# A change to a kernel

A Trainium2 kernel in raw Bass. Each change is traced through the code before it is run; then its result is given, and at the end why.

## The inputs

From the reference program:

~~~python
kernel_name = 'mk_decoder_postln_d1_seqx_r4_542f23'
~~~

The reference program's inputs, by name, type and shape:

~~~text
x: float32 [8, 512, 256]
ctx_1024: float32 [8, 512, 256]
L0_attn_Wqkv: float32 [256, 768]
L0_attn_Wout: float32 [256, 256]
L0_xattn_w_q: float32 [256, 256]
L0_xattn_b_q: float32 [256]
L0_xattn_w_k: float32 [256, 256]
L0_xattn_b_k: float32 [256]
L0_xattn_w_v: float32 [256, 256]
L0_xattn_b_v: float32 [256]
L0_xattn_w_o: float32 [256, 256]
L0_xattn_b_o: float32 [256]
L0_ffn_gate_w: float32 [8, 256]
L0_ffn_we_gate: float32 [8, 256, 256]
L0_ffn_we_up: float32 [8, 256, 256]
L0_ffn_we_down: float32 [8, 256, 256]
L0_ffn_ws_gate: float32 [512, 256]
L0_ffn_ws_up: float32 [512, 256]
L0_ffn_ws_down: float32 [256, 512]
~~~

## The kernel

This version passes the check below. Parts that the changes do not touch are left out, as marked.

~~~python
import concourse.bass as bass
from concourse import mybir
from contextlib import ExitStack
import numpy as np
F32 = mybir.dt.float32
F32R = mybir.dt.float32r
ALU = mybir.AluOpType
ACT = mybir.ActivationFunctionType
AX = mybir.AxisListType
P = 128
B, T, D = 8, 512, 256
H, HD = 16, 16
TT = T // P
FC = D // P
# ... lines 15 to 60 left out
def attention_phase(nc, x, xT, cT, w_att, tables, b_cols, bo_rows, x2, hbm_self, hbm_ck, hbm_cq, slots_x, sums):
    with ExitStack() as ctx:
        def sb(name, shape, dt=F32):
            return ctx.enter_context(nc.sbuf_tensor(name, shape, dt))
        def sem(name):
            return ctx.enter_context(nc.semaphore(name))
# ... lines 67 to 77 left out
        on = sb("on", [P, TT, D])
# ... lines 79 to 246 left out
        def _(pool):
# ... lines 248 to 261 left out
            def half(h, k):
                for s in range(STEPS):
                    for kind, n, b in tasks(h, s, k):
                        if kind in ("q", "k"):
# ... lines 266 to 270 left out
                            nc.gpsimd.tensor_tensor(cosq[:, c, :], cosq[:, c, :], rot[:, c, :], ALU.add) \
# ... lines 272 to 279 left out
                        if kind in ("w0", "w1"):
                            a, at = int(kind[1]), slice(2 * n, 2 * n + 2)
                            pool.wait_ge(mv_done[a], b * TT + 2 * n + 2)
                            nc.gpsimd.tensor_tensor(rstd[:, at, :], mv[:, at, 1:2], eps[:, at, :], ALU.add) \
# ... lines 284 to 287 left out
                        if kind == "x1b":
                            pool.wait_ge(ln_done[SELF], b * TT + TT)
                            wait_done(pool, read["w1"], "w1", b - 1, 1)
                            for t in range(TT):
                                nc.gpsimd.tensor_tensor(x1b[:, t, :], x1[:, t, :], bo[:, :], ALU.add) \
# ... lines 293 to 394 left out
        def _(dve):
# ... lines 396 to 402 left out
            def split_lo(kind, b, n, out, high, bias=None, value=None):
                value = bank(kind, n) if value is None else value
                dve.wait_ge(hi_done[kind], upto(kind, b, n))
                if bias is None:
                    ins = nc.vector.tensor_tensor(out, value, high.bitcast(F32), ALU.subtract)
                else:
                    ins = nc.vector.scalar_tensor_tensor(out=out, in0=value, scalar=bias, in1=high.bitcast(F32),
                                                         op0=ALU.add, op1=ALU.subtract)
# ... lines 411 to 421 left out
            def task(kind, n, b):
# ... lines 423 to 462 left out
                if kind in ("w0", "w1"):
# ... lines 464 to 476 left out
                    nc.vector.tensor_tensor(res[:, at, :], bank(kind, n).rearrange("p (t n) -> p t n", t=2),
                                            (x1b if a else xin)[:, at, :], ALU.add).then_inc(read[kind], 1)
# ... lines 479 to 586 left out
                (a, b), g, c = inst, s // TT, s % TT
                h, n = HG * g + j, HG * s + j
                if n >= NSC:
                    pe.wait_ge(exp_done[a], b * NMAX + n - NSC + 1)
                elif before:
                    pe.wait_ge(exp_done[before[0]], before[1] * NMAX + NMAX)
                if c == 0 and j == 0:
                    pe.wait_ge(mrow_in[a][g % 2], b * 64 + (g // 2) * 32 + 32)
                nc.tensor.matmul(ps_sc[:, n % NSC, :], qk[:, 1, h, P * c:P * c + P], qk[:, 0, h, :],
                                 start=True, stop=True).then_inc(st_done[a], 1)
            def head_outputs(inst, before, s):
                (a, b), g, c = inst, s // TT, s % TT
                pe.wait_ge(exp_done[a], b * NMAX + HG * s + HG)
                if s == 0:
                    v = "cv" if a else "v"
                    pe.wait_ge(read[v], upto(v, b, 1))
                if c == 0:
                    if g:
                        pe.wait_ge(oev_done[a], b * NG + g)
                    elif before:
                        pe.wait_ge(oev_done[before[0]], before[1] * NG + NG)
                for j in range(HG):
                    ins = nc.tensor.matmul(ps_out[32 * j:32 * j + 32, :], va[:, a, c, HG * g + j, :],
                                           prob[:, s % 2, j, :], start=(c == 0), stop=(c == TT - 1),
                                           tile_position=(0, 32 * j))
                ins.then_inc(pv_done[a], 1)
            def half(h, k):
                cur, nxt, prv = instances(h, k)
                if h == FIRST and isinstance(k, int) and k == 0:
                    pe.wait_ge(w_ready, 5)
                for s in range(STEPS):
                    ahead = [(inst, prv if inst is cur else cur or prv, n) for inst, n in maxima_of(s, cur, nxt)]
                    for j in range(HG):
                        if j == PV_AT:
                            if s == 0 and unfinished(h, k):
                                head_outputs(prv, None, STEPS - 1)
                            if s and cur:
                                head_outputs(cur, prv, s - 1)
                        if cur:
                            scores(cur, prv, s, j)
                        if ahead:
                            scores_max(*ahead[j])
                        if j == JOB_AT:
                            for kind, n, b in tasks(h, s, k):
                                if kind in job_done:
                                    job(kind, n, b, k)
            every_period(pe, half)
NE = 8
NSHARED = 2
EXPERTS = list(range(NE, NE + NSHARED)) + list(range(NE))
NX = len(EXPERTS)
I = 256
IC = I // P
CAP = -(-5 * B * T * 2 // (4 * NE))
PLACES = NE * CAP
CH = 256
CT = CH // P
NCH = CAP // CH
CHUNKS = NE * NCH
CLEAR = PLACES // (B * P)
assert CAP % CH == 0 and NE % 2 == 0 and NCH >= 4
BF16 = mybir.dt.bfloat16
U32 = mybir.dt.uint32
ROUTE_STEPS = 29
SELECTED = 16
CHOSEN = 19
TOKENS = B * T
ROW_W, ROW_N = D, D + NE
ROW = D + 2 * NE
PICKS = 3
KEPT = NCH
HELD = 3
EARLY = 2
JOBS = [(i, 0) for i in range(B)] + [(i, 1) for i in range(B - EARLY, B)] + [(i, 1) for i in range(B - EARLY)]
LATE = B + EARLY
MARGIN = 4
SPARE_P = 32
SPARE_A = CAP // (B * SPARE_P)
def moe_phase(nc, x2, slots_x, sums, w_moe, w_gate, index, numbers, out):
    with ExitStack() as ctx:
        def sb(name, shape, dt=F32):
            return ctx.enter_context(nc.sbuf_tensor(name, shape, dt))
        def sem(name):
            return ctx.enter_context(nc.semaphore(name))
        w1 = sb("we1", [P, 2, 3, FC, I], F32R)
        wraw = sb("weraw", [P, 2, 3, FC, I])
        wg = sb("wg", [P, 2, FC, NE], F32R)
        wgraw = sb("wgraw", [P, FC, NE])
        ident = sb("ident2", [P, P])
        before = sb("before", [P, P], BF16)
        ones = sb("ones", [P, P], BF16)
        idx = sb("idx", [P, 2, TT, NE])
        mhalf = sb("mhalf2", [P, TT, 1])
        mone = sb("mone", [P, TT, 1])
        eps = sb("eps2", [P, TT, 1])
        warm = sb("warm", [P, 2, B])
        xin = sb("x2in", [P, HELD, TT, ROW])
        tok = sb("tok", [P, TT, 1])
        spare = sb("spare", [P, NCH, CT, 1])
        xf = sb("x2f", [P, B, 2, FC, T], F32R)
        sg = sb("sg", [P, 2, T])
        h = sb("h", [P, 2, T])
        hf = sb("hf", [P, 2, 2, IC, T], F32R)
        ym = sb("ym", [P, MARGIN, TT, D])
        st6 = sb("st62", [P, 2, TT, 6])
        mv = sb("mv2", [P, 2, TT, 2])
        rstd = sb("rstd2", [P, 2, TT, 1])
        shift = sb("shift", [P, 2, TT, 1])
        r4 = sb("r4", [P, 8, TT, 1])
        r32 = sb("r32", [P, 9, TT, NE])
        choice = sb("choice", [P, 2, TT, NE])
        prod = sb("prod", [P, 2, TT, NE])
        place2 = sb("place2", [P, 2, TT])
        scat = sb("scat", [P, HELD, 2, TT], U32)
        sel = sb("sel", [P, TT + 1, NE], BF16)
        carry = sb("carry", [P, 1, NE])
        xs = sb("xs", [P, NCH, CT, ROW])
        cw = sb("cw", [P, KEPT, CT, 1])
        extra = sb("extra", [P, CT, 1])
        dest = sb("dest", [P, KEPT, CT], U32)
        ys = sb("ys", [P, NCH, CT, D])
        with nc.sbuf_tensor("we", [P, 3, 2, 3, FC, I], F32R) as shared_room:
            w0, w2, w3 = (shared_room[:, k, :, :, :, :] for k in range(3))
        weights = (w0, w1[:, :, :, :, :], w2, w3)
        sums_room = sb("totals", [P, 9, TT, D])
        def total(n):
            return sums_room[:, n, :, :]
        ps_gu = ctx.enter_context(nc.psum_tensor("ps_gu", [P, 4, T], F32))
        ps_dn = ctx.enter_context(nc.psum_tensor("ps_dn", [P, 2, T], F32))
        ps_t = ctx.enter_context(nc.psum_tensor("ps_t", [P, 2, T], F32))
        logits = ps_t[:, 1, 0:TT * NE].rearrange("p (t e) -> p t e", t=TT)
        counts = ps_t[:, 1, P:P + (TT + 1) * NE].rearrange("p (t e) -> p t e", e=NE)
        w_in = [sem("w_in0"), sem("w_in1")]
        wg_in, idx_in = sem("wg_in"), sem("idx_in")
        w_hi, w_lo, consts, ready = sem("we_hi"), sem("we_lo"), sem("consts2"), sem("ready")
        x_in = [sem(f"x2_in{q}") for q in range(HELD)]
        xt_done, xhi_done, xlo_done = sem("xt2_done"), sem("xhi_done"), sem("xlo_done")
        logits_done, shift_done, exp_done, step_done, cnt_done = (
            sem("logits_done"), sem("shift_done"), sem("rexp_done"), sem("step_done"), sem("cnt_done"))
        gu_done, silu_done, h_done, hhi_done, hlo_done = (
            sem("gu_done"), sem("silu_done"), sem("h_done"), sem("hhi_done"), sem("hlo_done"))
        dn_done, ym_done = sem("dn_done"), sem("ym_done")
        sums_out = [sem("sums_out0"), sem("sums_out1")]
        scattered = [sem(f"scattered{q}") for q in range(HELD)]
        xs_in = [sem(f"xs_in{c}") for c in range(NCH)]
        picked = sem("picked")
        added = [sem(f"added{c}") for c in range(NCH)]
        even_in = [sem(f"even_in{s}") for s in range(3)]
        odd_in = [sem(f"odd_in{n}") for n in range(HELD)]
        both_done, total_done, moments_done, rstd_done, norm_done = (
            sem("both_done"), sem("total_done"), sem("moments_done"), sem("rstd2d"), sem("norm_done"))
        out_done = sem("out_done")
        TURNS, NJ = B * FC, len(JOBS)
        PER_BLOCK = 16 * 2 * TT
        block = ctx.enter_context(nc.Block())
        def after(eng, s, value):
            if not (isinstance(value, int) and value <= 0):
                eng.wait_ge(s, value)
        def by_pairs(eng, count, body, unit=1):
            def pair(k):
                for j in range(2 * unit):
                    body(k, j)
            pair(0)
            if count > 4 * unit:
                with eng.Fori(1, count // (2 * unit) - 1) as k:
                    pair(k)
            pair(count // (2 * unit) - 1)
# ... lines 754 to 757 left out
        def of_job(j, c):
            return 2 * j + c + 1 + (CHUNKS if j >= LATE else 0)
        def of_chunk(g):
            return 2 * LATE + g + 1
        def gu_of_job(j, k):
            return 4 * j + k + 1 + (2 * CHUNKS if j >= LATE else 0)
        def gu_of_chunk(g, k):
            return 4 * LATE + 2 * g + k + 1
        def out_of_job(j, pair):
            return 2 * j + pair + 1 + (CT * CHUNKS if j >= LATE else 0)
        def out_of_chunk(g, t):
            return 2 * LATE + CT * g + t + 1
# ... lines 770 to 779 left out
        def _(sp):
            def load_block(i):
                sp.dma_start(xin[:, i % HELD, :, 0:D], odd_rows[i]).then_inc(x_in[i % HELD], 16)
# ... lines 783 to 795 left out
            for i in range(B):
                sp.wait_ge(ym_done, out_of_job(i, 1))
                sp.dma_start(even_rows[i], ym[:, i % MARGIN, :, :]).then_inc(sums_out[i % 2], 16)
                if i + HELD < B:
                    sp.wait_ge(scattered[i % HELD], PER_BLOCK * (i // HELD + 1))
                    load_block(i + HELD)
# ... lines 802 to 806 left out
            for i in range(B - HELD, B):
                sp.wait_ge(scattered[i % HELD], PER_BLOCK * (i // HELD + 1))
# ... lines 809 to 824 left out
            def load_odd(n):
                sp.dma_start(xin[:, n % HELD, :, 0:D], odd_rows[JOBS[B + n][0]]).then_inc(odd_in[n % HELD], 16)
            for c in range(NCH):
                sp.wait_ge(added[c], 16 * CT * (NE - 1))
            sp.wait_ge(dn_done, of_chunk(CHUNKS - NCH - 1))
# ... lines 830 to 833 left out
            for n in range(HELD):
# ... lines 835 to 837 left out
            for n in range(B):
                if n + HELD < B:
                    sp.wait_ge(both_done, n + 1)
                    load_odd(n + HELD)
# ... lines 842 to 849 left out
        def _(pool):
# ... lines 851 to 864 left out
            for i in range(B):
                q = i % HELD
# ... lines 867 to 869 left out
                        nc.gpsimd.indirect_dma_start(
                            rows_x, bass.IndirectOffsetOnAxis(ap=scat[:, q, c, t:t + 1], axis=0), xin[:, q, t, :],
                            None, bounds_check=PLACES - 1, oob_is_err=False).then_inc(scattered[q], 16)
            def add(kk, j):
                g, c, e = chunk_of(kk, j), j % NCH, 2 * kk + j // NCH
                if c == 0 and is_chunk(g - 2 * NCH):
                    for n in range(NCH):
                        wait_alone(pool, added[n], 16 * CT * (e - 1), consts, 9)
                wait_alone(pool, picked, PICKS * (g + 1), consts, 9)
                wait_alone(pool, ym_done, out_of_chunk(g, CT - 1), consts, 9)
                for t in range(CT):
                    nc.gpsimd.indirect_dma_start(
                        x2 if j // NCH else sums, bass.IndirectOffsetOnAxis(ap=dest[:, c, t:t + 1], axis=0),
                        ys[:, c, t, :], None, bounds_check=TOKENS + CAP - 1, oob_is_err=True, compute_op=ALU.add) \
                        .then_inc(added[c], 16)
            for q in range(2):
                pool.wait_ge(sums_out[q], 16 * (B // 2))
            by_pairs(pool, CHUNKS, add, NCH)
            def both(n):
                pool.wait_ge(even_in[n // 3], 16 * (2 if n // 3 == 2 else 3))
                pool.wait_ge(odd_in[n % HELD], 16 * (n // HELD + 1))
                nc.gpsimd.tensor_tensor(total(n), total(n), xin[:, n % HELD, :, 0:D], ALU.add).then_inc(both_done, 1)
            for n in range(2):
                both(n)
            for n in range(B):
                q = n % 2
                if n + 2 < B:
                    both(n + 2)
                pool.wait_ge(moments_done, 2 * TT * (n + 1))
                if n >= 2:
                    pool.wait_ge(norm_done, TT * (n - 1))
                nc.gpsimd.tensor_tensor(shift[:, q, :, :], mv[:, q, :, 0:1], mone[:, :, :], ALU.mult).then_inc(rstd_done, 1)
                nc.gpsimd.tensor_tensor(rstd[:, q, :, :], mv[:, q, :, 1:2], eps[:, :, :], ALU.add).then_inc(rstd_done, 1)
                pool.wait_ge(rstd_done, 4 * n + 2)
                nc.gpsimd.tensor_tensor(rstd[:, q, :, :], rstd[:, q, :, :], mhalf[:, :, :], ALU.pow) \
                    .then_inc(rstd_done, 1)
                pool.wait_ge(rstd_done, 4 * n + 3)
                nc.gpsimd.tensor_tensor(shift[:, q, :, :], shift[:, q, :, :], rstd[:, q, :, :], ALU.mult) \
                    .then_inc(rstd_done, 1)
        @block.scalar
        def _(act):
            act.wait_ge(wg_in, 16)
            nc.scalar.activation(wg[:, HI, :, :], wgraw[:, :, :], ACT.Copy).then_inc(w_hi, 1)
            def split_hi(at, par, loaded):
                act.wait_ge(w_in[par], 16 * loaded)
                nc.scalar.activation(weights[at][:, HI, :, :, :].rearrange("p a f i -> p (a f i)"),
                                     wraw[:, par, :, :, :].rearrange("p a f i -> p (a f i)"),
                                     ACT.Copy).then_inc(w_hi, 1)
            def x_hi(i, f):
                act.wait_ge(xt_done, i * FC + f + 1)
                nc.scalar.activation(xf[:, i, HI, f, :], ps_t[:, 0, :], ACT.Copy).then_inc(xhi_done, 1)
            def table(function, i):
                nc.scalar.activation(warm[:, int(function == ACT.Exp), i:i + 1], eps[:, 0, :], function)
            def scores(i):
                act.wait_ge(shift_done, i + 1)
                nc.scalar.activation(r32[:, 1, :, :], r32[:, 0, :, :], ACT.Exp).then_inc(exp_done, 1)
            def gate(j, c):
                act.wait_ge(gu_done, gu_of_job(j, 2 * c))
                if j == LATE:
                    act.wait_ge(h_done, of_chunk(CHUNKS - 2 + c))
                elif j:
                    act.wait_ge(h_done, of_job(j - 1, c))
                nc.scalar.activation(sg[:, c, :], ps_gu[:, 2 * c, :], ACT.Silu).then_inc(silu_done, 1)
            def h_hi(j, c):
                act.wait_ge(h_done, of_job(j, c))
                if c == 0:
                    if j in (LATE, LATE + 1):
                        act.wait_ge(dn_done, of_chunk(CHUNKS - 2 + j - LATE))
                    elif j >= 2:
                        act.wait_ge(dn_done, of_job(j - 2, 1))
                nc.scalar.activation(hf[:, j % 2, HI, c, :], h[:, c, :], ACT.Copy).then_inc(hhi_done, 1)
            def keep(j):
                for pair in range(2):
# ... lines 943 to 950 stand in the diff
                x_hi(0, f)
            split_hi(0, 0, 1)
            act.wait_ge(consts, 9)
            table(ACT.Exp, 0)
            scores(0)
            table(ACT.Silu, 0)
            for i in range(B):
                if i + 1 < B:
                    x_hi(i + 1, 0)
                gate(i, 0)
                if i + 1 < B:
                    x_hi(i + 1, 1)
                h_hi(i, 0)
                gate(i, 1)
                h_hi(i, 1)
                if i + 1 < B:
                    table(ACT.Exp, i + 1)
                    scores(i + 1)
                    table(ACT.Silu, i + 1)
                    keep(i)
                if 1 <= i + 1 < 4:
                    split_hi(i + 1, (i + 1) % 2, (i + 1) // 2 + 1)
            for j in range(B, LATE):
                for c in range(IC):
                    gate(j, c)
                    h_hi(j, c)
                keep(j - 1)
            def chunk_hi(g, p):
                act.wait_ge(xt_done, TURNS + g + 1)
                if is_chunk(g - 2):
                    act.wait_ge(gu_done, gu_of_chunk(g - 2, 1))
                else:
                    act.wait_ge(gu_done, gu_of_job(LATE - 2 + g, 3))
                nc.scalar.activation(xf[:, B - 2 + p, HI, :, 0:CH], ps_t[:, p, :].rearrange("p (f t) -> p f t", f=FC),
                                     ACT.Copy).then_inc(xhi_done, 1)
            def weigh(g, p, c, e):
                act.wait_ge(dn_done, of_chunk(g))
                act.wait_ge(picked, PICKS * (g + 1))
                after(act, added[c], 16 * CT * e)
                for t in range(CT):
                    nc.scalar.activation(ys[:, c, t, :], ps_dn[:, p, D * t:D * t + D], ACT.Copy,
                                         scale=cw[:, c, t, :]).then_inc(ym_done, 1)
            def chunk(kk, j):
                g, p = chunk_of(kk, j), j % 2
                if is_chunk(g - 2):
                    weigh(g - 2, p, (j - 2) % NCH, 2 * kk + (j - 2) // NCH)
                if is_chunk(g + 1):
                    chunk_hi(g + 1, 1 - p)
                act.wait_ge(gu_done, gu_of_chunk(g, 0))
                act.wait_ge(h_done, of_chunk(g - 2))
                nc.scalar.activation(sg[:, p, :], ps_gu[:, 2 * p, :], ACT.Silu).then_inc(silu_done, 1)
                act.wait_ge(h_done, of_chunk(g))
                if is_chunk(g - 2):
                    act.wait_ge(dn_done, of_chunk(g - 2))
                else:
                    act.wait_ge(dn_done, of_job(LATE - 2 + g, 1))
                nc.scalar.activation(hf[:, p, HI, :, 0:CH], h[:, p, :].rearrange("p (c t) -> p c t", c=IC),
                                     ACT.Copy).then_inc(hhi_done, 1)
                nxt = split_next(kk, j)
                if nxt:
                    n, par, loaded = nxt
                    act.wait_ge(dn_done, of_chunk(g - 3))
                    split_hi(2 + par, par, loaded)
            chunk_hi(0, 0)
            keep(LATE - 1)
            by_pairs(act, CHUNKS, chunk, NCH)
            def norm(n):
                act.wait_ge(rstd_done, 4 * n + 4)
                for t in range(TT):
                    nc.scalar.activation(total(n)[:, t, :], total(n)[:, t, :], ACT.Identity, scale=rstd[:, n % 2, t, :],
                                         bias=shift[:, n % 2, t, :]).then_inc(norm_done, 1)
            weigh(CHUNKS - 2, 0, NCH - 2, NE - 1)
            for j in range(LATE, NJ):
                for c in range(IC):
                    gate(j, c)
# ... lines 1026 to 1039 stand in the diff
        def _(dve):
            nc.vector.memset(sel[:, TT, :], 0.0)
            nc.vector.memset(carry[:, :, :], 0.0).then_inc(ready, 1)
            dve.wait_ge(w_hi, 1)
            nc.vector.tensor_tensor(wg[:, LO, :, :], wgraw[:, :, :], wg[:, HI, :, :].bitcast(F32), ALU.subtract) \
                .then_inc(ready, 1)
            def split_lo(at, par, n):
                dve.wait_ge(w_hi, n + 2)
                nc.vector.tensor_tensor(weights[at][:, LO, :, :, :].rearrange("p a f i -> p (a f i)"),
                                        wraw[:, par, :, :, :].rearrange("p a f i -> p (a f i)"),
                                        weights[at][:, HI, :, :, :].rearrange("p a f i -> p (a f i)").bitcast(F32),
                                        ALU.subtract).then_inc(w_lo, 1)
            def x_lo(i, f):
                dve.wait_ge(xhi_done, i * FC + f + 1)
                nc.vector.tensor_tensor(xf[:, i, LO, f, :], ps_t[:, 0, :], xf[:, i, HI, f, :].bitcast(F32),
                                        ALU.subtract).then_inc(xlo_done, 1)
            for f in range(FC):
                x_lo(0, f)
            split_lo(0, 0, 0)
            dve.wait_ge(ready, 2)
            dve.wait_ge(idx_in, 48)
            v = nc.vector
            mx, total_e, inv, top1, j1, top2, j2, den = (r4[:, k, :, :] for k in range(8))
            shifted, e, s, eq, cand, rest, pos, past, weight = (r32[:, k, :, :] for k in range(9))
            one, two = (choice[:, c, :, :] for c in range(2))
            number, first_place = (idx[:, c, :, :] for c in range(2))
            def wide(a):
                return a.to_broadcast([P, TT, NE])
            def make_step(i, done):
                def step(ins):
                    done[0] += 1
                    ins.then_inc(step_done, 1)
                    dve.wait_ge(step_done, i * ROUTE_STEPS + done[0])
                return step
            def choose(i):
                done = [0]
                step = make_step(i, done)
                dve.wait_ge(logits_done, i + 1)
                step(v.tensor_reduce(mx, logits, axis=AX.X, op=ALU.max))
                v.tensor_tensor(shifted, logits, wide(mx), ALU.subtract).then_inc(shift_done, 1)
                dve.wait_ge(exp_done, i + 1)
                step(v.tensor_reduce(total_e, e, axis=AX.X, op=ALU.add))
                step(v.reciprocal(inv, total_e))
                step(v.tensor_tensor(s, e, wide(inv), ALU.mult))
                step(v.tensor_reduce(top1, s, axis=AX.X, op=ALU.max))
                step(v.tensor_tensor(eq, s, wide(top1), ALU.is_equal))
                step(v.tensor_tensor(cand, eq, number, ALU.mult))
                step(v.tensor_reduce(j1, cand, axis=AX.X, op=ALU.min))
                step(v.tensor_tensor(one, number, wide(j1), ALU.is_equal))
                step(v.scalar_tensor_tensor(out=rest, in0=one, scalar=-2.0, in1=s, op0=ALU.mult, op1=ALU.add))
                step(v.tensor_reduce(top2, rest, axis=AX.X, op=ALU.max))
                step(v.tensor_tensor(eq, rest, wide(top2), ALU.is_equal))
                step(v.tensor_tensor(cand, eq, number, ALU.mult))
                step(v.tensor_reduce(j2, cand, axis=AX.X, op=ALU.min))
                step(v.tensor_tensor(two, number, wide(j2), ALU.is_equal))
                step(v.tensor_tensor(sel[:, 0:TT, :], one, two, ALU.add))
                assert done[0] == SELECTED, done
                step(v.scalar_tensor_tensor(out=den, in0=top1, scalar=1e-20, in1=top2, op0=ALU.add, op1=ALU.add))
# ... lines 1098 to 1109 stand in the diff
                step(v.tensor_tensor(prod[:, :, :, :].rearrange("p c t e -> p c (t e)"),
                                     choice[:, :, :, :].rearrange("p c t e -> p c (t e)"),
                                     pos.rearrange("p t e -> p (t e)").unsqueeze(1).to_broadcast([P, 2, TT * NE]),
                                     ALU.mult))
                step(v.tensor_reduce(place2[:, :, :].rearrange("p c t -> p (c t)"),
                                     prod[:, :, :, :].rearrange("p c t e -> p (c t) e"), axis=AX.X, op=ALU.add))
                if i >= HELD:
                    dve.wait_ge(scattered[q], PER_BLOCK * (i // HELD))
                step(v.tensor_copy(scat[:, q, :, :], place2[:, :, :]))
                step(v.tensor_copy(xin[:, q, :, ROW_W:ROW_W + NE], weight))
                step(v.tensor_copy(xin[:, q, :, ROW_N:ROW_N + 1], tok[:, :, :]))
                step(v.tensor_scalar(tok[:, :, :], tok[:, :, :], float(T), 0.0, ALU.add, ALU.add))
                assert done[0] == ROUTE_STEPS, done
            def product(j, c):
                dve.wait_ge(silu_done, of_job(j, c))
                dve.wait_ge(gu_done, gu_of_job(j, 2 * c + 1))
                if j == LATE:
                    dve.wait_ge(hlo_done, of_chunk(CHUNKS - 2 + c))
                elif j:
                    dve.wait_ge(hlo_done, of_job(j - 1, c))
                nc.vector.tensor_tensor(h[:, c, :], ps_gu[:, 2 * c + 1, :], sg[:, c, :], ALU.mult).then_inc(h_done, 1)
            def h_lo(j, c):
                dve.wait_ge(hhi_done, of_job(j, c))
                nc.vector.tensor_tensor(hf[:, j % 2, LO, c, :], h[:, c, :], hf[:, j % 2, HI, c, :].bitcast(F32),
                                        ALU.subtract).then_inc(hlo_done, 1)
            choose(0)
            for i in range(B):
                if i + 1 < B:
                    x_lo(i + 1, 0)
                product(i, 0)
# ... lines 1140 to 1150 stand in the diff
                for c in range(IC):
                    product(j, c)
                    h_lo(j, c)
            def pick(g, c, e):
                after(dve, added[c], 16 * CT * e)
                dve.wait_ge(xs_in[c], 16 * (e + 1))
                if is_chunk(g - 1):
                    dve.wait_ge(picked, PICKS * g)
                number_of = xs[:, c, :, ROW_N:ROW_N + 1]
                nc.vector.scalar_tensor_tensor(out=extra[:, :, :], in0=number_of, scalar=0.0, in1=spare[:, c, :, :],
                                               op0=ALU.is_equal, op1=ALU.mult).then_inc(picked, 1)
                nc.vector.tensor_copy(cw[:, c, :, :], xs[:, c, :, bass.ds(ROW_W + e, 1)]).then_inc(picked, 1)
                dve.wait_ge(picked, PICKS * g + 1)
                nc.vector.scalar_tensor_tensor(out=dest[:, c, :].unsqueeze(2), in0=number_of, scalar=float(TOKENS),
                                               in1=extra[:, :, :], op0=ALU.add, op1=ALU.add).then_inc(picked, 1)
            def chunk_lo(g, p):
                dve.wait_ge(xhi_done, TURNS + g + 1)
                x_part = xf[:, B - 2 + p, :, :, 0:CH]
                nc.vector.tensor_tensor(x_part[:, LO, :, :], ps_t[:, p, :].rearrange("p (f t) -> p f t", f=FC),
                                        x_part[:, HI, :, :].bitcast(F32), ALU.subtract).then_inc(xlo_done, 1)
            def chunk(kk, j):
                g, p = chunk_of(kk, j), j % 2
                if is_chunk(g + 1):
                    pick(g + 1, (j + 1) % NCH, 2 * kk + (j + 1) // NCH)
                    chunk_lo(g + 1, 1 - p)
                dve.wait_ge(silu_done, of_chunk(g))
                dve.wait_ge(gu_done, gu_of_chunk(g, 1))
                dve.wait_ge(hlo_done, of_chunk(g - 2))
                nc.vector.tensor_tensor(h[:, p, :], ps_gu[:, 2 * p + 1, :], sg[:, p, :], ALU.mult).then_inc(h_done, 1)
                dve.wait_ge(hhi_done, of_chunk(g))
                nc.vector.tensor_tensor(hf[:, p, LO, :, 0:CH], h[:, p, :].rearrange("p (c t) -> p c t", c=IC),
                                        hf[:, p, HI, :, 0:CH].bitcast(F32), ALU.subtract).then_inc(hlo_done, 1)
                nxt = split_next(kk, j)
                if nxt:
                    n, par, loaded = nxt
                    split_lo(2 + par, par, n)
            pick(0, 0, 0)
            chunk_lo(0, 0)
            by_pairs(dve, CHUNKS, chunk, NCH)
            def moments(n):
# ... lines 1191 to 1200 stand in the diff
                if n >= 2:
                    dve.wait_ge(norm_done, TT * (n - 1))
                for t in range(TT):
                    dve.wait_ge(moments_done, 2 * TT * n + TT + t)
                    nc.vector.bn_aggr(mv[:, q, t, :], st6[:, q, t, :]).then_inc(moments_done, 1)
            for j in range(LATE, NJ):
# ... lines 1207 to 1215 stand in the diff
            pe.wait_ge(consts, 9)
            def products(o, pairs):
                parts = ((HI, HI), (HI, LO), (LO, HI))
                for n, (l, r) in enumerate(pairs):
                    for k, (a, b) in enumerate(parts):
                        ins = nc.tensor.matmul(o, l(a), r(b), start=(n == 0 and k == 0),
                                               stop=(n == len(pairs) - 1 and k == len(parts) - 1))
                return ins
            def turn(i, f):
                if f == 0:
                    pe.wait_ge(x_in[i % HELD], 16 * (i // HELD + 1))
                after(pe, xlo_done, i * FC + f)
                for t in range(TT):
                    ins = nc.tensor.transpose(ps_t[:, 0, P * t:P * t + P], xin[:, i % HELD, t, P * f:P * f + P],
                                              ident[:, :])
                ins.then_inc(xt_done, 1)
            def count(i):
                pe.wait_ge(step_done, i * ROUTE_STEPS + SELECTED)
                nc.tensor.matmul(counts[:, :, :], before[:, :], sel[:, :, :], start=True, stop=False)
                for d in range(1, TT + 1):
                    ins = nc.tensor.matmul(counts[:, d:, :], ones[:, :], sel[:, 0:TT + 1 - d, :], start=False,
                                           stop=(d == TT))
                ins.then_inc(cnt_done, 1)
            def gate_up(j, c):
                i, n = JOBS[j]
                for kind in range(2):
                    read = h_done if kind else silu_done
                    if j == LATE:
                        pe.wait_ge(read, of_chunk(CHUNKS - 2 + c))
                    elif j:
                        pe.wait_ge(read, of_job(j - 1, c))
                    products(ps_gu[:, 2 * c + kind, :],
                             [(lambda a, f=f: weights[n][:, a, kind, f, P * c:P * c + P], lambda b, f=f: xf[:, i, b, f, :])
                              for f in range(FC)]).then_inc(gu_done, 1)
            def down(j):
                i, n = JOBS[j]
                pe.wait_ge(hlo_done, of_job(j, IC - 1))
                for pair in range(2):
# ... lines 1254 to 1260 stand in the diff
                                       [(lambda a, c=c: hf[:, j % 2, a, c, t:t + P], lambda b, c=c: weights[n][:, b, 2, c, :])
                                        for c in range(IC)])
                    ins.then_inc(dn_done, 1)
            def score(i):
                pe.wait_ge(xlo_done, i * FC + FC)
                after(pe, ready, i + 2)
                for t in range(TT):
                    ins = products(logits[:, t, :],
                                   [(lambda a, f=f, t=t: xf[:, i, a, f, P * t:P * t + P], lambda b, f=f: wg[:, b, f, :])
                                    for f in range(FC)])
                ins.then_inc(logits_done, 1)
            for f in range(FC):
                turn(0, f)
            pe.wait_ge(ready, 2)
            score(0)
            for i in range(B):
                if i + 1 < B:
                    turn(i + 1, 0)
                if i == 0:
                    pe.wait_ge(w_lo, 1)
                gate_up(i, 0)
                count(i)
                if i + 1 < B:
                    turn(i + 1, 1)
                gate_up(i, 1)
                if i + 1 < B:
                    score(i + 1)
                    down(i)
            def chunk_turn(g, p, c, e):
                pe.wait_ge(xs_in[c], 16 * (e + 1))
                if is_chunk(g - 2):
                    pe.wait_ge(xlo_done, TURNS + g - 1)
                else:
                    pe.wait_ge(xlo_done, TURNS)
                    pe.wait_ge(ready, B + 2)
                for f in range(FC):
                    for t in range(CT):
                        at = CH * f + P * t
                        ins = nc.tensor.transpose(ps_t[:, p, at:at + P], xs[:, c, t, P * f:P * f + P], ident[:, :])
                ins.then_inc(xt_done, 1)
            def chunk_down(g, p, at):
                pe.wait_ge(hlo_done, of_chunk(g))
                if is_chunk(g - 2):
                    pe.wait_ge(ym_done, out_of_chunk(g - 2, CT - 1))
                else:
                    pe.wait_ge(ym_done, out_of_job(LATE - 1, g))
                for t in range(CT):
                    ins = products(ps_dn[:, p, D * t:D * t + D],
                                   [(lambda a, c=c: hf[:, p, a, c, P * t:P * t + P], lambda b, c=c: weights[at][:, b, 2, c, :])
                                    for c in range(IC)])
                ins.then_inc(dn_done, 1)
            def chunk(kk, j):
                g, p, at = chunk_of(kk, j), j % 2, 2 + j // NCH
                if is_chunk(g + 1):
                    chunk_turn(g + 1, 1 - p, (j + 1) % NCH, 2 * kk + (j + 1) // NCH)
                pe.wait_ge(xlo_done, TURNS + g + 1)
                if j % NCH == 0:
                    pe.wait_ge(w_lo, 2 * kk + j // NCH + NSHARED + 1)
                for kind in range(2):
                    pe.wait_ge(h_done if kind else silu_done, of_chunk(g - 2))
                    for c in range(IC):
                        ins = products(ps_gu[:, 2 * p + kind, CH * c:CH * c + CH],
                                       [(lambda a, f=f: weights[at][:, a, kind, f, P * c:P * c + P],
                                         lambda b, f=f: xf[:, B - 2 + p, b, f, 0:CH]) for f in range(FC)])
                    ins.then_inc(gu_done, 1)
                if is_chunk(g - 1):
                    chunk_down(g - 1, 1 - p, 2 + (j - 1) % (2 * NCH) // NCH)
            pe.wait_ge(w_lo, 2)
            for j in range(B, LATE):
                for c in range(IC):
                    gate_up(j, c)
                down(j - 1)
            chunk_turn(0, 0, 0, 0)
            down(LATE - 1)
            by_pairs(pe, CHUNKS, chunk, NCH)
            gate_up(LATE, 0)
            chunk_down(CHUNKS - 1, (CHUNKS - 1) % 2, 3)
            gate_up(LATE, 1)
            for j in range(LATE + 1, NJ):
# ... lines 1340 to 1342 left out
            down(NJ - 1)
# ... lines 1344 to 1395 left out
~~~

## The check

Each version is built for the chip and then run in the instruction-level simulator with its race detector on. The run must end, and the outputs must be finite and agree with the reference within bounds. A version can fail by a data race, a semaphore race, a deadlock, NaN or inf, wrong values, a read of memory that it has not written, or a refusal by the build. The simulator fills memory that was never written with NaN and refuses most reads of bytes that still belong to an earlier tile. The race detector takes semaphore waits and drains, with what follows from them, as order. Queue order serves between TensorE's matmuls and transposes, except in the row-tile case below; on another engine it does not order a compute instruction's write after an earlier compute instruction's read, whatever the distance. It also counts as data races, when nothing orders them, two engines on one PSUM bank and 32-partition quadrant, reads included; two matmuls from different row tiles of one tiling mode into one bank and quadrant; and two Pool instructions in which different Q7 cores both read or both write the same 16 partitions, the cores being counted from each operand's start partition. A wait on an engine's compute instruction covers its earlier compute instructions. Most reads of SBUF or PSUM bytes last written under another tensor's name are refused, padding included.

## Change 1, to the kernel above

~~~diff
--- before.py
+++ after.py
@@ -943,8 +943,6 @@
                     act.wait_ge(dn_done, of_job(j, pair))
                     if pair == 0 and MARGIN <= j < B + MARGIN:
                         act.wait_ge(sums_out[j % 2], 16 * ((j - MARGIN) // 2 + 1))
-                    if pair == 0 and j >= B + MARGIN:
-                        act.wait_ge(total_done, 2 * (j - MARGIN - B + 1))
                     nc.scalar.activation(ym[:, j % MARGIN, 2 * pair:2 * pair + 2, :].rearrange("p t d -> p (t d)"),
                                          ps_dn[:, pair, :], ACT.Copy).then_inc(ym_done, 1)
             for f in range(FC):
@@ -1026,14 +1024,14 @@
                     h_hi(j, c)
                     if j == LATE and c == 0:
                         weigh(CHUNKS - 1, 1, NCH - 1, NE - 1)
-                    n = 2 * (j - LATE - 2) + c - 2
-                    if n >= 0 and c == 0:
-                        norm(n)
-                if j > LATE:
+                    if c == 0 and j > LATE + 2:
+                        norm(2 * (j - LATE - 2) - 1 - (j == NJ - 1))
+                if LATE < j <= B + MARGIN:
                     keep(j - 1)
-                if n >= 0 and c == 1:
-                    norm(n)
-            keep(NJ - 1)
+                if j == LATE + 2:
+                    norm(0)
+                if j > LATE + 2:
+                    norm(2 * (j - LATE - 2) - (j == NJ - 1))
             for n in range(6, B):
                 norm(n)
         @block.vector
@@ -1098,12 +1096,14 @@
                 step(v.reciprocal(inv, den))
                 step(v.tensor_tensor(weight, s, wide(inv), ALU.mult))
                 assert done[0] == CHOSEN, done
-            def place(i):
-                q, done = i % HELD, [CHOSEN]
-                step = make_step(i, done)
+            def take_counts(i):
+                step = make_step(i, [CHOSEN])
                 dve.wait_ge(cnt_done, i + 1)
                 step(v.tensor_tensor(pos, counts[:, 0:TT, :], carry[:, :, :].to_broadcast([P, TT, NE]), ALU.add))
                 v.tensor_tensor(carry[:, :, :], carry[:, :, :], counts[:, TT:TT + 1, :], ALU.add).then_inc(ready, 1)
+            def place(i):
+                q, done = i % HELD, [CHOSEN + 1]
+                step = make_step(i, done)
                 step(v.tensor_scalar(past, pos, float(CAP), float(PLACES), ALU.is_ge, ALU.mult))
                 step(v.tensor_tensor(pos, pos, first_place, ALU.add))
                 step(v.tensor_tensor(pos, pos, past, ALU.add))
@@ -1140,11 +1140,12 @@
                 if i + 1 < B:
                     x_lo(i + 1, 1)
                 h_lo(i, 0)
+                take_counts(i)
+                product(i, 1)
+                h_lo(i, 1)
                 place(i)
                 if 1 <= i < 4:
                     split_lo(i, i % 2, i)
-                product(i, 1)
-                h_lo(i, 1)
                 if i + 1 < B:
                     choose(i + 1)
             for j in range(B, LATE):
@@ -1191,10 +1192,15 @@
                 q = n % 2
                 dve.wait_ge(both_done, n + 1)
                 for pair in range(2):
-                    dve.wait_ge(ym_done, out_of_job(B + n, pair))
                     mine = total(n)[:, 2 * pair:2 * pair + 2, :]
-                    nc.vector.tensor_tensor(mine, mine, ym[:, (B + n) % MARGIN, 2 * pair:2 * pair + 2, :], ALU.add) \
-                        .then_inc(total_done, 1)
+                    if n < MARGIN:
+                        dve.wait_ge(ym_done, out_of_job(B + n, pair))
+                        nc.vector.tensor_tensor(mine, mine, ym[:, (B + n) % MARGIN, 2 * pair:2 * pair + 2, :],
+                                                ALU.add).then_inc(total_done, 1)
+                    else:
+                        dve.wait_ge(dn_done, of_job(B + n, pair))
+                        flat = mine.rearrange("p t d -> p (t d)")
+                        nc.vector.tensor_tensor(flat, ps_dn[:, pair, :], flat, ALU.add).then_inc(total_done, 1)
                     dve.wait_ge(total_done, 2 * n + pair + 1)
                     for t in range(2 * pair, 2 * pair + 2):
                         nc.vector.bn_stats(st6[:, q, t, :], total(n)[:, t, :]).then_inc(moments_done, 1)
@@ -1207,9 +1213,8 @@
                 for c in range(IC):
                     product(j, c)
                     h_lo(j, c)
-                    n = 2 * (j - LATE - 2) + c - 1
-                    if n >= 0:
-                        moments(n)
+                    if j >= LATE + 2 and (j, c) != (NJ - 2, 1):
+                        moments(2 * (j - LATE - 2) + c - (j == NJ - 1))
             moments(B - 1)
         @block.tensor
         def _(pe):
@@ -1254,7 +1259,10 @@
                     if j == LATE:
                         pe.wait_ge(ym_done, out_of_chunk(CHUNKS - 2 + pair, CT - 1))
                     else:
-                        after(pe, ym_done, out_of_job(j - 1, pair) if j else 0)
+                        if j > B + MARGIN:
+                            pe.wait_ge(total_done, 2 * (j - 1 - B) + pair + 1)
+                        else:
+                            after(pe, ym_done, out_of_job(j - 1, pair) if j else 0)
                     for half in range(2):
                         t = P * (2 * pair + half)
                         ins = products(ps_dn[:, pair, D * half:D * half + D],
~~~

### Trace

1. The diff, hunk by hunk.
- ACT `keep`: the `total_done` wait for `j >= B + MARGIN` is removed (`ym`, `ps_dn`).
- ACT tail loop: new schedule for `keep` and `norm` (`total(n)`, `rstd`, `shift`, `norm_done`).
- DVE `place` is split into `take_counts` and `place` (`pos`, `carry`, `counts`, `step_done`, `ready`).
- DVE first loop: `product(i, 1)` and `h_lo(i, 1)` move ahead of `place(i)`.
- DVE `moments`: for `n >= MARGIN` the sum reads `ps_dn` directly and waits on `dn_done`.
- DVE tail loop: new schedule for `moments`.
- PE `down`: for `j > B + MARGIN` it waits on `total_done` instead of `ym_done`.

2. Constants. B=8, TT=4, LATE=10, MARGIN=4. `JOBS` holds 8+2+6=16 entries, so NJ=16. CAP=1280, NCH=5, CHUNKS=40.

3. Which jobs are kept? The loop before the chunks keeps 7 and 8, `keep(LATE - 1)` keeps 9, and `LATE < j <= B + MARGIN` gives j=11 and 12, so jobs 10 and 11. Jobs 0 to 11 are copied to `ym`; jobs 12 to 15 are not. The removed wait applied only to jobs 12 and up, which are no longer kept, so nothing is left unguarded by it.

4. Does `moments` match? For n=0..3 it reads `ym` of jobs 8..11, all kept. For n=4..7 it waits `dn_done` at `of_job(12..15, pair)`. The new operand is one PSUM tensor and one SBUF tensor, fp32, [128, 512], with an SBUF output: legal on VectorE, which may take at most one tensor from PSUM.

5. Who refills `ps_dn` after that read? `down(13)` waits `total_done` at 2*(13-1-8)+pair+1 = 9+pair, which is the add of `moments(4)` for that pair. `down(14)` waits 11 and 12, `down(15)` waits 13 and 14. `down(12)` falls to the `ym_done` branch on job 11, which ACT still evacuates. The bank conflict is closed by `pe.wait_ge(total_done, 2 * (j - 1 - B) + pair + 1)`.

6. The split of `place`. `take_counts` steps from 19 to 20. `place` starts at 20 and runs nine steps (`past`, two `pos` adds, `prod`, `place2`, `scat`, two `xin` copies, `tok`), ending at 29 = ROUTE_STEPS, so the assertion holds. The `carry` add still raises `ready`; the next block's `score` waits `ready` before `logits_done`, and `choose` waits on that, so the next use of `carry` is ordered. `counts` is read before `ready` rises, so `count(i+1)`, which PE issues after `score(i+1)`, cannot overwrite it early.

7. Could the moved order hang? `take_counts(i)` needs `cnt_done`, given by `count(i)`, which PE issues after `gate_up(i, 0)` and before `gate_up(i, 1)`. It needs only step 16 of `choose(i)`, already issued. No cycle appears.

8. DVE tail schedule: `2 * (j - LATE - 2) + c - (j == NJ - 1)`.
- j=12: n=0, 1.
- j=13: n=2, 3.
- j=14: c=0 gives 4; c=1 is skipped.
- j=15: 5, 6. Then `moments(B - 1)` gives 7.
Each block comes exactly once.

9. ACT tail schedule: does each `norm` also come once?
- End of j=12: `norm(0)`.
- j=13: c=0 gives 2*1-1-0 = 1; the end gives 2.
- j=14: c=0 gives 4-1 = 3; the end gives 4-0 = 4.
- j=15: c=0 gives 6-1-1 = 4; the end gives 6-1 = 5.
- Then 6 and 7.
So `norm(4)` is issued twice. The `(j == NJ - 1)` correction matches the skipped `moments`, but `norm` has no matching skip at the end of j=14.

10. Does the first `norm(4)` block? It waits `rstd_done` at 20. Pool's n=4 needs `moments_done` 40, reached by `moments(4)` at j=14, c=0, whose inputs come from `down(12)`. Pool also needs `norm_done` 12, met by norms 0 to 2. It completes. The second finds 20 already met and runs too. The later waits only find `norm_done` larger than intended, so no hang follows from the duplicate.

11. What does the second run do to values? `norm` is in place: `total(n)` becomes `total * rstd + shift`. Between the two runs lie `gate(15, 0)` and `h_hi(15, 0)`; the latter waits on a DVE product that waits on that gate, so the second run reads the first run's result. It then scales and shifts normalised rows again, which is wrong unless the row already had mean 0 and variance near 1.

12. What does it do to `norm_done`? The count should be 4*(n+1) after `norm(n)`. After 0, 1, 2, 3, 4, 4 it is already 24, before `norm(5)`. Printed waits rely on 24 meaning `norm(5)`:
- Pool at n=7: `pool.wait_ge(norm_done, TT * (n - 1))` = 24, then it writes `shift[:, 1]` and `rstd[:, 1]`.
- DVE in `moments(7)`: `dve.wait_ge(norm_done, TT * (n - 1))` = 24, then `bn_aggr` writes `mv[:, 1]`.

13. Is there another order between ACT's `norm(5)`, which reads `rstd[:, 1]` and `shift[:, 1]`, and Pool's n=7 writes? Pool also waits `moments_done` 64, from `moments(7)`. That follows `moments(6)` and `h_lo(15, 1)`, which need `h_hi(15, 1)`; ACT issues `norm(5)` after that. `down(15)` needs only `hlo_done` and `total_done`. Nothing in these chains depends on `norm(5)`, so its reads and Pool's overwrite are unordered: a data race on every schedule for a detector that counts waits.

14. The other pair: Pool's n=5 reads of `mv[:, 1]` against `moments(7)`. `both(7)` precedes those reads on Pool, so `both_done` 8 does not cover them, and 24 no longer implies `norm(5)`. This is unordered as well.

15. The output stores stand in left-out lines, so a collision between the second `norm(4)` and a store of `total(4)` is not counted.

16. Weighing: the duplicated `norm(4)` gives two faults. Unordered accesses to `rstd`, `shift` and `mv` arise during the run; the twice-normalised block appears only when outputs are compared. The forecast is a data race first, with wrong values as the second candidate.

Verdict before the run: it fails with a data race (chance of passing: 3 in 100).

### Result

The version failed with a data race.

~~~text
RaceCondition: Single-core race (core 0)
WRITE(totals) without proper synchronization with prior op READ(totals) that updates out_done to 80, but this WRITE only waited on out_done >= 16. The prior op is SDMA packets on HWDGE queue of SP (qSPDynamicHW) engines 0,1,2,3,4,5,6,7,8,9,10,11,12,13,14,15 (#696 on engine 0).
Prior Instruction I-9652 :  SP DMACopy wait:S[norm_done]>=20 out=[dt.float32@out_set+262144:[[1024, 128], [1, 1024]]] in=[dt.float32@totals_set+4096:[[9216, 128], [1, 1024]]] queue=qSPDynamicHW mode=Copy oob_is_err=True cce_op=AluOpType.bypass single_packet=False ant_dge_precooked=True  update:S[out_done]+=16
Current Instruction I-11370 : ACT Activation wait:S[rstd2d]>=20 out=[dt.float32@totals_set+4096:[[9216, 128], [1, 256]]] in=[dt.float32@totals_set+4096:[[9216, 128], [1, 256]], dt.float32@shift_set:[[8, 128], [1, 1]], dt.float32@rstd2_set:[[8, 128], [1, 1]], 0] func=ActivationFunctionType.Identity  update:S[norm_done]++1
~~~

## Trying a fix

Step 9 found it: I-11370 is the second `norm(4)` (`rstd2d` 20, `totals` offset 4096), rewriting block 4 while I-9652, its store, reads after `norm_done` 20. That is step 15's collision. Job NJ - 2 needs its closing `norm` skipped, matching the skipped `moments`.

~~~diff
--- before.py
+++ after.py
@@ -1031,5 +1031,5 @@
                 if j == LATE + 2:
                     norm(0)
-                if j > LATE + 2:
+                if j > LATE + 2 and j != NJ - 2:
                     norm(2 * (j - LATE - 2) - (j == NJ - 1))
             for n in range(6, B):
~~~

The norms now run 0; 1, 2; 3; 4, 5; 6, 7, so `norm_done` 24 again means `norm(5)`, and each block is normalised once before its store. `norm(4)` waits on `moments(4)`, issued a job earlier, and `moments(6)` needs only 20, so no cycle appears. The risk is a fault hidden behind this one, in the direct `ps_dn` reads or the split `place`; their counts check out, and the left-out stores likely wait on unchanged counts. Chance of passing: 90 in 100.

The patched version passed the check.

The pass confirms that removing the extra call clears the reported race and leaves the outputs within bounds; the patched version was not run on a chip. It cures the fault and gives up nothing of the change except that duplicate. "Job NJ - 2 needs its closing `norm` skipped" is too strong: that call could stay if the c=0 call at j=15 were dropped instead. No run tested the other hunks alone.

## Why change 1 failed

The rule that decides the case is the message's: a compute instruction's write needs the completion of an earlier DMA's read of the same bytes. The order known to the second call stops at an earlier store. Before the change, `n = 2 * (j - LATE - 2) + c - 2` gave blocks 0 to 5 once each over jobs 13 to 15, and the last loop gave 6 and 7. No block was rewritten after its count had released it.

A chip would be harmed too: the Trainium skill's architecture overview calls unsynchronised concurrent access to the same memory a real hazard, and the store could send twice-normalised rows.

The trace in hindsight. Step 9 decided it. The pairs forecast in steps 13 and 14 (`rstd`, `shift`, `mv`) are not the one reported. The reported pair is the one that step 15 set aside because the store stands in left-out lines.

The early `norm_done` 24 of step 12 follows from the printed code, but no run shows whether the detector would report those pairs. Whether the twice-normalised block of steps 11 and 16 reaches the output depends on when the store reads, which no run shows either. The patched version has neither fault: it calls each `norm` once, so 24 again means `norm(5)`.

To carry over. When a change replaces a loop's schedule by index formulas with a last-trip correction, list every call it makes and check that each index occurs exactly once. A repeated in-place step can both rewrite a released buffer and advance the count that others wait on.
